# A change to a kernel

A Trainium2 kernel in raw Bass. Each change is traced through the code before it is run; then its result is given, and at the end why.

## The inputs

From the reference program:

~~~python
kernel_name = 'mk_conv_attn_hybrid_d2_conv_nchw96_f8f633'
~~~

The reference program's inputs, by name, type and shape:

~~~text
x: float32 [8, 96, 64, 64]
L0_conv_ln1_g: float32 [96]
L0_conv_ln1_b: float32 [96]
L0_conv_skip_scale: float32 [96]
L0_conv_ln2_g: float32 [96]
L0_conv_ln2_b: float32 [96]
L0_conv_skip_scale2: float32 [96]
L0_conv_in_proj_w: float32 [384, 96]
L0_conv_conv2d_w: float32 [192, 1, 3, 3]
L0_conv_conv2d_b: float32 [192]
L0_conv_x_proj_w: float32 [4, 38, 192]
L0_conv_dt_projs_w: float32 [4, 192, 6]
L0_conv_dt_projs_b: float32 [4, 192]
L0_conv_A_logs: float32 [768, 16]
L0_conv_Ds: float32 [768]
L0_conv_out_norm_g: float32 [192]
L0_conv_out_norm_b: float32 [192]
L0_conv_out_proj_w: float32 [96, 192]
L0_conv_cab_w1: float32 [32, 96, 3, 3]
L0_conv_cab_b1: float32 [32]
L0_conv_cab_w2: float32 [96, 32, 3, 3]
L0_conv_cab_b2: float32 [96]
L0_conv_ca_w1: float32 [3, 96, 1, 1]
L0_conv_ca_b1: float32 [3]
L0_conv_ca_w2: float32 [96, 3, 1, 1]
L0_conv_ca_b2: float32 [96]
L1_attn_Wqkv: float32 [96, 288]
L1_attn_bqkv: float32 [288]
L1_attn_Wff: float32 [96, 96]
L1_attn_bff: float32 [96]
L1_ffn_W1: float32 [384, 96]
L1_ffn_b1: float32 [384]
L1_ffn_W2: float32 [96, 384]
L1_ffn_b2: float32 [96]
~~~

## The kernel

This version passes the check below. Parts that the changes do not touch are left out, as marked.

~~~python
import concourse.bass as bass
import numpy as np
from concourse import mybir
from contextlib import ExitStack
F32 = mybir.dt.float32
BF16 = mybir.dt.bfloat16
F16 = mybir.dt.float16
F8 = mybir.dt.float8e5
ALU = mybir.AluOpType
ACT = mybir.ActivationFunctionType
AX_X = mybir.AxisListType.X
NB, C, H, W = 8, 96, 64, 64
L = H * W
DI = 2 * C
DA = 128
DR = DI - DA
NS = 16
RANK = 6
XR3 = 3 * (RANK + 2 * NS)
NDIR = 4
GROUPS = 32
HEADS = 6
HD = C // HEADS
HID = 4 * C
MT = HID // 128
SQ3 = 3
EPS = 1e-5
CH = 512
NCH = L // CH
RPC = CH // W
SC = 1024
NSC = L // SC
PAD = W + 2
CRR = 16
CRC = CRR * W
CONVR = H // CRR
SLOTS = 2
CREDIT = 4
RING = 6
CRING = 4
LAG = 4
PRE_AT = 3
Y_AT = 2
LN_EXP_SET = 6
def column_map():
    at, cols = 0, {}
# ... lines 47 to 57 left out
def phase_columns():
    at, cols = 0, {}
    for name, shape in (("w_in", (512,)), ("w_x3", (NDIR, 3, XR3)), ("cab1", (3, C)), ("cab2", (3, C))):
        cols[name] = (at, shape)
        at += int(np.prod(shape))
    return cols, at
def setup_columns():
    at, cols = 0, {}
    for name, shape in (("conv_w", (9,)), ("a_log", (6, NS)), ("ds", (2, NDIR)), ("dt_w", (8, 128)), ("sel", (2, NS)), ("w1_t", (HID,)), ("w2_t", (MT, C))):
        cols[name] = (at, shape)
        at += int(np.prod(shape))
    return cols, at
def build(nc, x, weights, phase_weights, setup_weights, out, gate_dram, gn_dram):
# ... lines 71 to 75 left out
    def put(name, shape, dt):
        size = int(np.prod(shape[1:])) * (4 if dt == F32 else 2 if dt in (BF16, F16) else 1)
        t = nc.alloc_sbuf_tensor_at(name, shape, dt, offset=place[0])
        place[0] += (size + 31) // 32 * 32
        return t
# ... lines 81 to 94 left out
    def at(name, shape, dt, offset):
        return nc.alloc_sbuf_tensor_at(name, shape, dt, offset=base + offset)
    KB16 = L * 4
    B0 = 6 * KB16
    PADB = (PAD * PAD * 4 + 31) // 32 * 32
    B1, B2, C0 = B0 + PADB, B0 + 2 * PADB, B0 + 3 * PADB
    def big(name, slot, parts=128):
        return at(name, [parts, L], F32, slot)
    def col(name, p=128, i=None):
        first, shape = cols[name]
        ap = wt[0:p, first:first + int(np.prod(shape))]
        if len(shape) == 2:
            ap = ap.rearrange("p (a b) -> p a b", a=shape[0])
        if len(shape) == 3:
            ap = ap.rearrange("p (a b c) -> p a b c", a=shape[0], b=shape[1])
        return ap if i is None else ap[:, i:i + 1]
    def phase_col(t, name, p=128):
        first, shape = pcols[name]
        first -= post_col if first >= post_col else x3_col if first >= x3_col else 0
        ap = t[0:p, first:first + int(np.prod(shape))]
        if len(shape) == 2:
            ap = ap.rearrange("p (a b) -> p a b", a=shape[0])
        if len(shape) == 3:
            ap = ap.rearrange("p (a b c) -> p a b c", a=shape[0], b=shape[1])
        return ap
    def scol(t, name, p=128):
        first, shape = scols[name]
        ap = t[0:p, first:first + int(np.prod(shape))]
        return ap.rearrange("p (a b) -> p a b", a=shape[0]) if len(shape) == 2 else ap
# ... lines 124 to 146 left out
    def scan_buf(name, ring=None):
        first = [next(scan_place) for _ in range(ring or 1)][0]
        return at(name, [128, SC] if ring is None else [128, ring, SC], F32, first)
# ... lines 150 to 188 left out
    with ExitStack() as ctx:
        ps2 = [ctx.enter_context(nc.psum_tensor(f"ps{i}", [128, SC], F32)) for i in range(4)]
# ... lines 191 to 196 left out
        scan_init pre_mm dt_abs dt_exp dt_ln dt_relu dt_back dt_low dt_log delta_ready du_ready
        b_mm c_mm decayed c_copied dbu_ready scanned carried weighted summed y_taken
        back_in yr_mm yr_copied on_mean_mm on_centered on_squared on_var_mm on_log on_rsqrt on_unit on_affine
        gated out_mm x1_ready ln2_mean_mm ln2_centered ln2_squared ln2_var_mm ln2_log ln2_rsqrt ln2_unit
# ... lines 201 to 206 left out
        S = {n: ctx.enter_context(nc.semaphore(n)) for n in names}
# ... lines 208 to 210 left out
        def load_x(sp, b, nat_in, tok_in):
            sp.dma_start(x_nat[:, :], xv[bass.ds(b, 1)].rearrange("a c l -> (a c) l")).then_inc(nat_in, 16)
            with sp.Fori(0, GROUPS) as g:
                sp.dma_start(x_tok[:, bass.ds(g, 1), :].rearrange("p a c -> p (a c)"),
                             xt[bass.ds(b * GROUPS + g, 1)].rearrange("a p c -> (a p) c")).then_inc(tok_in, 16)
        with nc.Block() as block:
            @block.sync
            def _(sp):
                sp.dma_start(wt[:, :], weights).then_inc(S["w_loaded"], 16)
                sp.dma_start(setup[:, :], setup_weights).then_inc(S["w_loaded"], 16)
                load_x(sp, 0, S["w_loaded"], S["w_loaded"])
                sp.wait_ge(S["w_loaded"], 48 + 16 * GROUPS)
            @block.scalar
            def _(act):
                act.wait_ge(S["w_loaded"], 48 + 16 * GROUPS)
                nc.scalar.activation(a_neg[:, :, :], scol(setup, "a_log"), ACT.Exp).then_inc(S["setup_act"], 1)
# ... lines 227 to 253 left out
        def ln_exp_tables(act):
            act.add_instruction(mybir.InstLoadActFuncSet(name=nc.get_next_instruction_name(),
                                                         act_func_set_id=LN_EXP_SET, ins=[], outs=[]))
        def sl(j):
            return slice(j * CH, (j + 1) * CH) if isinstance(j, int) else bass.ds(j * CH, CH)
        def rows(j, by=0):
            return slice(j * RPC + by, j * RPC + by + RPC) if isinstance(j, int) else bass.ds(j * RPC + by, RPC)
        def rc(ap):
            return ap.rearrange("p (r w) -> p r w", w=W)
        def staggered(*stages):
            for t in range(NCH + max(lag for lag, _ in stages)):
                for lag, stage in sorted(stages, key=lambda s: -s[0]):
                    if 0 <= t - lag < NCH:
                        stage(t - lag)
        def wait_free(eng, freed, j, slots=1):
            if j >= slots:
                eng.wait_ge(freed, j - slots + 1)
        def ln_sum(pe, j, src, ready, bank, freed, done):
            pe.wait_ge(ready, j + 1)
            wait_free(pe, freed, j)
            pe.matmul(bank[0:C, :], col("ones_c", C), src[0:C, sl(j)], start=True, stop=True).then_inc(done, 1)
        def ln_center(dve, j, src, bank, mean_mm, cen, centered):
            dve.wait_ge(mean_mm, j + 1)
            dve.tensor_tensor(cen[:, sl(j)], src[0:C, sl(j)], bank[0:C, :], ALU.subtract).then_inc(centered, 1)
        def ln_square(act, j, cen, centered, sq, squared):
            act.wait_ge(centered, j + 1)
            act.activation(sq[:, sl(j)], cen[:, sl(j)], ACT.Square).then_inc(squared, 1)
        def ln_root(act, j, bank, var_mm, root, logged, done, p=C):
            act.wait_ge(var_mm, j + 1)
            act.activation(root[:, sl(j)], bank[0:p, :], ACT.Ln, bias=col("eps", p)).then_inc(logged, 1)
            act.wait_ge(logged, j + 1)
            act.activation(root[:, sl(j)], root[:, sl(j)], ACT.Exp, scale=-0.5).then_inc(done, 1)
        def ln_unit(dve, j, cen, root, rooted, unit, done):
            dve.wait_ge(rooted, j + 1)
            dve.tensor_tensor(unit[0:C, sl(j)], cen[:, sl(j)], root[:, sl(j)], ALU.mult).then_inc(done, 1)
# ... lines 289 to 292 left out
                def _(sp):
                    sp.dma_start(w_in_sb[:, :], phase_weights[:, 0:x3_col]).then_inc(S["w_in_in"], 16)
                    sp.wait_ge(S["gn_ready"], NCH)
                    sp.dma_start(gn_dram, gn_t[:, :]).then_inc(S["gn_stored"], 16)
                @block.gpsimd
                def _(pool):
                    for i in range(2):
                        pool.memset(pad[i][:, :, :], 0.0).then_inc(S["pads_zero"], 1)
# ... lines 301 to 309 left out
                    def affine(j):
                        act.wait_ge(S["ln1_unit"], j + 1)
                        act.activation(cen1[:, sl(j)], cen1[:, sl(j)], ACT.Identity, bias=col("ln1", C, 1),
                                       scale=col("ln1", C, 0)).then_inc(S["ln1_ready"], 1)
                    def z_out(j):
                        act.wait_ge(S["za_mm"], j + 1)
                        act.copy(gate_a[:, sl(j)], bank["za"]).then_inc(S["za_out"], 1)
                        act.wait_ge(S["zr_mm"], j + 1)
                        act.copy(gate_r[:, sl(j)], bank["zr"][0:DR, :]).then_inc(S["zr_out"], 1)
# ... lines 319 to 342 left out
                    def normalise(j):
                        four = lambda ap: ap.rearrange("p (g t) -> p g t", g=4)
                        scale = gn_small[:, 4 * j:4 * j + 4].unsqueeze(2).broadcast_to([C, 4, 128])
                        shift = gn_small[:, 32 + 4 * j:36 + 4 * j].unsqueeze(2).broadcast_to([C, 4, 128])
                        dve.wait_ge(S["x_turned"], j + 1)
                        dve.tensor_tensor(four(gn_t[:, sl(j)]), four(bank[f"turn{j % 2}"][0:C, :]), scale, ALU.mult)\
                           .then_inc(S["gn_scaled"], 1)
                        dve.wait_ge(S["gn_scaled"], j + 1)
                        dve.tensor_tensor(four(gn_t[:, sl(j)]), four(gn_t[:, sl(j)]), shift, ALU.add)\
                           .then_inc(S["gn_ready"], 1)
                    def x_out(j):
                        if j == 0:
                            dve.wait_ge(S["pads_zero"], 2)
                        dve.wait_ge(S["xi_mm"], j + 1)
                        dve.tensor_copy(pad[0][:, rows(j, 1), 1:W + 1], rc(bank["xi"])).then_inc(S["xi_out"], 1)
                        dve.wait_ge(S["xr_mm"], j + 1)
                        dve.tensor_copy(pad[1][:, rows(j, 1), 1:W + 1], rc(bank["xr"])).then_inc(S["xr_out"], 1)
# ... lines 360 to 376 left out
                    def turn(j):
                        wait_free(pe, S["gn_scaled"], j, 2)
                        for q in range(4):
                            mm = pe.transpose(bank[f"turn{j % 2}"][0:C, q * 128:(q + 1) * 128], x_tok[:, 4 * j + q, :],
                                              col("ident"))
                        mm.then_inc(S["x_turned"], 1)
                    def in_proj(j):
                        pe.wait_ge(S["ln1_ready"], j + 1)
                        for name, lo, hi_ in (("xi", 0, 128), ("xr", 128, 256), ("za", 256, 384), ("zr", 384, 512)):
                            wait_free(pe, S[name + "_out"], j)
                            pe.matmul(bank[name], w_in[:, lo:hi_], cen1[:, sl(j)], start=True, stop=True)\
                              .then_inc(S[name + "_mm"], 1)
# ... lines 389 to 397 left out
                def _(sp):
                    sp.dma_start(w_x3_sb[:, :], phase_weights[:, x3_col:post_col]).then_inc(S["w_x3_in"], 16)
                    sp.wait_ge(S["gates_ready"], NCH)
                    sp.dma_start(gate_dram[0:DA, :], gate_a[:, :]).then_inc(S["gates_stored"], 16)
                    sp.dma_start(gate_dram[DA:DI, :], gate_r[:, :]).then_inc(S["gates_stored"], 16)
                    sp.wait_ge(S["gates_stored"], 32)
                    sp.wait_ge(S["gn_stored"], 16)
# ... lines 405 to 411 left out
                                mm = pe.matmul(ps[0][s], conv_diag[:, t, :],
                                               pad[0][:, rows(j, t // 3), t % 3:t % 3 + W],
                                               start=(t == 0), stop=(t == 8))
                            mm.then_inc(S["conv_mm"], 1)
                    pe.wait_ge(S["u_ready"], NCH + SLOTS)
                    pe.wait_ge(S["ur_ready"], CONVR)
                    pe.wait_ge(S["w_x3_in"], 16)
                    for k in range(NDIR):
                        with pe.Fori(0, NCH // SLOTS) as pair_of:
                            for s in range(SLOTS):
                                j = pair_of * SLOTS + s
                                by_col = ua[:, :].rearrange("p (h w) -> p w h", w=W)[:, rows(j), :]
                                pe.wait_ge(S["xp_rest"], k * NCH + j + 1)
                                o = ps[2][s][0:XR3, :]
                                pe.matmul(o, phase_col(w_x3_sb, "w_x3")[:, k, 0, :], ua[:, sl(j)], start=True, stop=False)
                                pe.matmul(rc(o), phase_col(w_x3_sb, "w_x3")[:, k, 1, :], by_col, start=False, stop=False)
                                pe.matmul(o, phase_col(w_x3_sb, "w_x3")[:, k, 2, :], ur[:, sl(j)],
                                          start=False, stop=True).then_inc(S["xp_mm"], 1)
                @block.scalar
                def _(act):
                    act.sem_inc(S["u_ready"], SLOTS)
                    with act.Fori(0, NCH // SLOTS) as pair_of:
                        for s in range(SLOTS):
                            j = pair_of * SLOTS + s
                            act.wait_ge(S["conv_mm"], j + 1)
                            act.activation(ua[:, sl(j)], ps[0][s], ACT.Silu, bias=col("conv_b", 128, 0))\
                               .then_inc(S["u_ready"], 1)
                            act.activation(gate_a[:, sl(j)], gate_a[:, sl(j)], ACT.Silu)
                            act.activation(gate_r[:, sl(j)], gate_r[:, sl(j)], ACT.Silu)\
                               .then_inc(S["gates_ready"], 1)
                        act.wait_ge(S["conv_r"], 9 * pair_of + 9)
                        part = bass.ds(pair_of * CRC, CRC)
                        act.activation(ur[0:DR, part], conv_acc[0:DR, part], ACT.Silu,
                                       bias=col("conv_b", 128, 1)[0:DR, :])
                        turned = ur[DR:128, :].rearrange("p (w h) -> p h w", h=H)[:, bass.ds(pair_of * CRR, CRR), :]
                        act.activation(turned, rc(conv_acc[DR:128, part]), ACT.Silu,
                                       bias=col("conv_b", 128, 1)[DR:128, :]).then_inc(S["ur_ready"], 1)
                    act.wait_ge(S["gates_stored"], 32)
                    act.wait_ge(S["gn_stored"], 16)
                    for k in range(NDIR):
                        with act.Fori(0, NCH // SLOTS) as pair_of:
                            for s in range(SLOTS):
                                j = pair_of * SLOTS + s
                                act.wait_ge(S["xp_mm"], k * NCH + j + 1)
                                act.copy(hi[:, sl(j)], ps[2][s][0:XR3, :]).then_inc(S["xp_hi"], 1)
                                act.wait_ge(S["xp_rest"], k * NCH + j + 1 + SLOTS)
                                act.copy(mid[:, sl(j)], rest[:, sl(j)]).then_inc(S["xp_mid"], 1)
                @block.vector
                def _(dve):
                    with dve.Fori(0, CONVR) as j:
                        acc = rc(conv_acc[:, bass.ds(j * CRC, CRC)])
                        for t in range(9):
                            tap = pad[1][:, bass.ds(j * CRR + t // 3, CRR), t % 3:t % 3 + W]
                            weight = col("conv_wr")[:, t:t + 1]
                            if t == 0:
                                dve.tensor_scalar(acc, tap, weight, None, ALU.mult).then_inc(S["conv_r"], 1)
                            else:
                                dve.wait_ge(S["conv_r"], 9 * j + t)
                                dve.scalar_tensor_tensor(acc, tap, weight, acc, ALU.mult, ALU.add)\
                                   .then_inc(S["conv_r"], 1)
                    dve.sem_inc(S["xp_rest"], SLOTS)
                    for k in range(NDIR):
                        with dve.Fori(0, NCH // SLOTS) as pair_of:
                            for s in range(SLOTS):
                                j = pair_of * SLOTS + s
                                dve.wait_ge(S["xp_hi"], k * NCH + j + 1)
                                dve.scalar_tensor_tensor(rest[:, sl(j)], hi[:, sl(j)], col("minus_ab", XR3, 0),
                                                         ps[2][s][0:XR3, :], ALU.mult, ALU.add)\
                                   .then_inc(S["xp_rest"], 1)
                                dve.wait_ge(S["xp_mid"], k * NCH + j + 1)
                                dve.scalar_tensor_tensor(parts[:, k, sl(j)], mid[:, sl(j)], col("minus_ab", XR3, 1),
                                                         rest[:, sl(j)], ALU.mult, ALU.add).then_inc(S["xp_ready"], 1)
        def scan():
            pb, pc, py = ps2[0:2], ps2[2], ps2[3]
            def chunk_at(eng, T, c):
                if isinstance(c, int):
                    return c if T < 3 else NSC - 1 - c
                return eng.snap(c if T < 3 else c * -1 + (NSC - 1))
            def span(first, n):
                return slice(first, first + n) if isinstance(first, int) else bass.ds(first, n)
            def chunk(t, T, at):
                if T % 3 == 1:
                    return t[:, :].rearrange("p (h w) -> p w h", w=W)[:, span(at * (SC // H), SC // H), :]
                return t[:, span(at * SC, SC)]
            def like(t, T):
                return t.rearrange("p (w h) -> p w h", h=H) if T % 3 == 1 else t
            def part_cols(at, k, q):
                return parts[:, k, span(at * SC + q * CH, CH)]
            def each_chunk(body, eng):
                for T in range(6):
                    body(T, 0, (T - 1, NSC - 1) if T > 0 else None, (T, 1))
                    with eng.Fori(1, NSC - 1) as c:
                        body(T, c, (T, c - 1), (T, c + 1))
                    body(T, NSC - 1, (T, NSC - 2), (T + 1, 0) if T < 5 else None)
            with nc.Block() as block:
                @block.tensor
                def _(pe):
                    pe.sem_inc(S["summed"], CREDIT)
                    def spread(T, at, bank, kind, n):
                        for q in range(2):
                            mm = pe.matmul(bank[:, q * CH:(q + 1) * CH], sel[:, T % 3, n, :],
                                           part_cols(at, 2 * (T // 3) + kind, q), start=True, stop=True)
                        return mm
                    def pre_dt(T, at):
                        ways = [(2 * (T // 3) + T % 3,) * 2] if T % 3 < 2 else \
                            [(2 * (T // 3) + h, 4 + 2 * (T // 3) + h) for h in range(2)]
                        for q in range(2):
                            for i, (k, w) in enumerate(ways):
                                for p in range(3):
                                    mm = pe.matmul(pc[:, q * CH:(q + 1) * CH], dt_w[:, p, w, :],
                                                   part_cols(at, k, q), start=(i == 0 and p == 0),
                                                   stop=(i == len(ways) - 1 and p == 2))
                        mm.then_inc(S["pre_mm"], 1)
                    def add_up(g, n):
                        if n == 0:
                            pe.wait_ge(S["y_taken"], g + CREDIT)
                        pe.wait_ge(S["weighted"], g * NS + n + 1 + CREDIT)
                        for q in range(2):
                            mm = pe.matmul(py[:, q * CH:(q + 1) * CH], col("ident"),
                                           state[:, n % RING, q * CH:(q + 1) * CH],
                                           start=(n == 0), stop=(n == NS - 1))
                        mm.then_inc(S["summed"], 1)
                    def steps(T, c, previous, following):
                        g = c + T * NSC
                        at = chunk_at(pe, T, c)
                        for n in range(NS):
                            pe.wait_ge(S["dbu_ready"], g * NS + n - 1 + CREDIT)
                            spread(T, at, pb[n % 2], 0, n).then_inc(S["b_mm"], 1)
                            pe.wait_ge(S["c_copied"], g * NS + n + CREDIT)
                            if n == 0 or n == PRE_AT + 1 and following:
                                pe.wait_ge(S["dt_relu"], g + 1 + (n > 0))
                            spread(T, at, pc, 1, n).then_inc(S["c_mm"], 1)
                            if n >= LAG:
                                add_up(g, n - LAG)
                            elif previous:
                                add_up(g - 1, NS + n - LAG)
                            if n == PRE_AT and following:
                                next_at = chunk_at(pe, *following)
                                pe.wait_ge(S["c_copied"], g * NS + n + 1 + CREDIT)
                                pre_dt(following[0], next_at)
                    pre_dt(0, 0)
                    each_chunk(steps, pe)
                    for n in range(NS - LAG, NS):
                        add_up(6 * NSC - 1, n)
                @block.scalar
                def _(act):
                    ln_exp_tables(act)
                    act.sem_inc(S["c_copied"], CREDIT)
                    act.sem_inc(S["decayed"], CREDIT)
                    def softplus_1(T, g):
                        bias = col("dt_b", 128, T)
                        act.wait_ge(S["pre_mm"], g + 1)
                        act.wait_ge(S["dt_low"], g + CREDIT)
                        act.activation(zexp[:, :], pc[:, :], ACT.Abs, bias=bias).then_inc(S["dt_abs"], 1)
                        act.wait_ge(S["delta_ready"], g + CREDIT)
                        act.activation(relu_v[:, :], pc[:, :], ACT.Relu, bias=bias).then_inc(S["dt_relu"], 1)
                    def softplus_2(g):
                        act.wait_ge(S["dt_abs"], g + 1)
                        act.activation(zexp[:, :], zexp[:, :], ACT.Exp, scale=-1.0).then_inc(S["dt_exp"], 1)
                    def softplus_3(g):
                        act.wait_ge(S["dt_exp"], g + 1)
                        act.activation(log_z[:, :], zexp[:, :], ACT.Ln, bias=col("one")).then_inc(S["dt_ln"], 1)
                    def steps(T, c, previous, following):
                        g = c + T * NSC
                        for n in range(NS):
                            if n == 0:
                                act.wait_ge(S["delta_ready"], g + 1 + CREDIT)
                            act.wait_ge(S["scanned"], g * NS + n - 1 + CREDIT)
                            act.activation(decay[:, n % 2, :], delta[:, :], ACT.Exp,
                                           scale=a_neg[:, T, n:n + 1]).then_inc(S["decayed"], 1)
                            act.wait_ge(S["c_mm"], g * NS + n + 1)
                            act.wait_ge(S["weighted"], g * NS + n + 1 - CRING + CREDIT)
                            act.copy(c_sb[:, n % CRING, :], pc[:, :]).then_inc(S["c_copied"], 1)
                            if following:
                                if n == PRE_AT:
                                    softplus_1(following[0], g + 1)
                                if n == PRE_AT + 1:
                                    softplus_2(g + 1)
                                if n == PRE_AT + 2:
                                    softplus_3(g + 1)
                    softplus_1(0, 0)
                    softplus_2(0)
                    softplus_3(0)
                    each_chunk(steps, act)
                @block.vector
                def _(dve):
                    for q in ("scanned", "carried", "dbu_ready", "y_taken", "delta_ready"):
                        dve.sem_inc(S[q], CREDIT)
                    def u_of(T, at):
                        return chunk(ur if T % 3 == 2 else ua, T, at)
                    def carry_on(T, g, n):
                        last = SC - 1 if T < 3 else 0
                        dve.wait_ge(S["scanned"], g * NS + n + 1 + CREDIT)
                        dve.tensor_copy(carry[:, n:n + 1], state[:, n % RING, last:last + 1])\
                            .then_inc(S["carried"], 1)
                    def log_1(g):
                        dve.wait_ge(S["dt_exp"], g + 1)
                        dve.wait_ge(S["dt_log"], g + CREDIT)
                        dve.tensor_scalar(zback[:, :], zexp[:, :], 1.0, -1.0, ALU.add, ALU.add)\
                            .then_inc(S["dt_back"], 1)
                    def inputs(T, at, g):
                        dve.wait_ge(S["dt_log"], g + 1 + CREDIT)
                        dve.wait_ge(S["decayed"], g * NS + CREDIT)
                        dve.tensor_tensor(delta[:, :], relu_v[:, :], log_z[:, :], ALU.add)\
                           .then_inc(S["delta_ready"], 1)
                        dve.wait_ge(S["delta_ready"], g + 1 + CREDIT)
                        dve.wait_ge(S["dbu_ready"], g * NS + CREDIT)
                        dve.tensor_tensor(like(du[:, :], T), like(delta[:, :], T), u_of(T, at), ALU.mult)\
                           .then_inc(S["du_ready"], 1)
                    def take_y(T, at, g):
                        y = chunk(yr if T % 3 == 2 else ya, T, at)
                        dve.wait_ge(S["summed"], g * NS + NS + CREDIT)
                        dve.wait_ge(S["y_taken"], g + CREDIT)
                        if T in (0, 2):
                            d = d_sum[:, 0:1] if T == 0 else d_sum[:, 1:2]
                            dve.scalar_tensor_tensor(y, u_of(T, at), d, py[:, :], ALU.mult, ALU.add)\
                               .then_inc(S["y_taken"], 1)
                        else:
                            dve.tensor_tensor(y, y, like(py[:, :], T), ALU.add).then_inc(S["y_taken"], 1)
                    def steps(T, c, previous, following):
                        g = c + T * NSC
                        before = (previous[0], chunk_at(dve, *previous)) if previous else None
                        after = (following[0], chunk_at(dve, *following)) if following else None
                        way = slice(None, None, 1 if T < 3 else -1)
                        if isinstance(c, int) and c == 0:
                            dve.wait_ge(S["scanned"], g * NS + CREDIT)
                            dve.memset(carry[:, :], 0.0).then_inc(S["scan_init"], 1)
                            dve.wait_ge(S["scan_init"], T + 1)
                        dve.wait_ge(S["du_ready"], g + 1)
                        for n in range(NS):
                            dve.wait_ge(S["b_mm"], g * NS + n + 1)
                            dve.wait_ge(S["scanned"], g * NS + n - 1 + CREDIT)
                            dve.tensor_tensor(dbu[:, n % 2, :], pb[n % 2][:, :], du[:, :], ALU.mult)\
                               .then_inc(S["dbu_ready"], 1)
                            if n > 0:
                                carry_on(T, g, n - 1)
                            dve.wait_ge(S["decayed"], g * NS + n + 1 + CREDIT)
                            if n >= RING:
                                dve.wait_ge(S["summed"], g * NS + n - RING + 1 + CREDIT)
                            elif n < NS % RING:
                                dve.wait_ge(S["summed"], g * NS + n - NS % RING + 1 + CREDIT)
                            dve.wait_ge(S["carried"], g * NS + n - 1 + CREDIT)
                            dve.wait_ge(S["dbu_ready"], g * NS + n + 1 + CREDIT)
                            dve.tensor_tensor_scan(state[:, n % RING, way], decay[:, n % 2, way], dbu[:, n % 2, way],
                                                   carry[:, n:n + 1], ALU.mult, ALU.add).then_inc(S["scanned"], 1)
                            if n == Y_AT and before:
                                take_y(*before, g - 1)
                            if n == PRE_AT + 2 and after:
                                log_1(g + 1)
                        carry_on(T, g, NS - 1)
                        if after:
                            inputs(*after, g + 1)
                    log_1(0)
                    inputs(0, 0, 0)
                    each_chunk(steps, dve)
                    take_y(5, 0, 6 * NSC - 1)
                @block.gpsimd
                def _(pool):
                    pool.sem_inc(S["weighted"], CREDIT)
                    pool.sem_inc(S["dt_low"], CREDIT)
                    pool.sem_inc(S["dt_log"], CREDIT)
                    def log_2(g):
                        pool.wait_ge(S["dt_back"], g + 1)
                        pool.tensor_tensor(zback[:, :], zexp[:, :], zback[:, :], ALU.subtract)\
                            .then_inc(S["dt_low"], 1)
                    def log_3(g):
                        pool.wait_ge(S["dt_low"], g + 1 + CREDIT)
                        pool.wait_ge(S["dt_ln"], g + 1)
                        pool.tensor_tensor(log_z[:, :], log_z[:, :], zback[:, :], ALU.add)\
                            .then_inc(S["dt_log"], 1)
                    def steps(T, c, previous, following):
                        g = c + T * NSC
                        for n in range(NS):
                            pool.wait_ge(S["carried"], g * NS + n + 1 + CREDIT)
                            pool.wait_ge(S["c_copied"], g * NS + n + 1 + CREDIT)
                            pool.tensor_tensor(state[:, n % RING, :], state[:, n % RING, :], c_sb[:, n % CRING, :],
                                               ALU.mult).then_inc(S["weighted"], 1)
                            if following and n == PRE_AT + 4:
                                log_2(g + 1)
                            if following and n == PRE_AT + 6:
                                log_3(g + 1)
                    log_2(0)
                    log_3(0)
                    each_chunk(steps, pool)
        def post_a(img):
            bank = dict(zip(("yr", "on_mean", "on_var", "out", "ln2_mean", "ln2_var", "cab1_0", "cab1_1"),
                            sum(ps, [])))
            with nc.Block() as block:
                @block.sync
                def _(sp):
                    sp.dma_start(gate_a2[:, :], gate_dram[0:DA, :]).then_inc(S["back_in"], 16)
                    sp.dma_start(gate_r2[:, :], gate_dram[DA:DI, :]).then_inc(S["back_in"], 16)
                    sp.dma_start(gn_2[:, :], gn_dram).then_inc(S["back_in"], 16)
                    sp.dma_start(post_w[:, :], phase_weights[:, post_col:n_pcols]).then_inc(S["post_w_in"], 16)
                    sp.wait_ge(S["x1_ready"], NCH)
                    sp.dma_start(x_nat2[:, :], img(xv)).then_inc(S["x_back"], 16)
                @block.tensor
                def _(pe):
                    first = cols["ident"][0] + DR
                    hi_ = wt[:, first:first + 128]
                    def fold(j):
                        turned = yr[:, :].rearrange("p (w h) -> p h w", h=H)[:, rows(j), :]
                        wait_free(pe, S["yr_copied"], j)
                        pe.matmul(bank["yr"], col("ident"), yr[:, sl(j)], start=True, stop=False)
                        pe.matmul(rc(bank["yr"]), hi_, turned, start=False, stop=True).then_inc(S["yr_mm"], 1)
                    def sum_192(j, a, r, name, ready, freed, done):
                        pe.wait_ge(ready, j + 1)
                        wait_free(pe, freed, j)
                        pe.matmul(bank[name], col("ones_di"), a[:, sl(j)], start=True, stop=False)
                        pe.matmul(bank[name], col("ones_di", DR), r[:, sl(j)],
                                  start=False, stop=True).then_inc(done, 1)
                    def out_proj(j):
                        pe.wait_ge(S["gated"], j + 1)
                        wait_free(pe, S["x1_ready"], j)
                        pe.matmul(bank["out"][0:C, :], col("w_out")[:, 0, :], ya[:, sl(j)], start=True, stop=False)
                        pe.matmul(bank["out"][0:C, :], col("w_out", DR)[:, 1, :], yrc[:, sl(j)],
                                  start=False, stop=True).then_inc(S["out_mm"], 1)
                    staggered((0, fold),
                              (1, lambda j: sum_192(j, ya, yrc, "on_mean", S["yr_copied"], S["on_centered"],
                                                    S["on_mean_mm"])),
                              (2, lambda j: sum_192(j, sqa, sqr, "on_var", S["on_squared"], S["on_log"],
                                                    S["on_var_mm"])),
                              (4, out_proj),
                              (5, lambda j: ln_sum(pe, j, x1, S["x1_ready"], bank["ln2_mean"], S["ln2_centered"],
                                                   S["ln2_mean_mm"])),
                              (6, lambda j: ln_sum(pe, j, sq2, S["ln2_squared"], bank["ln2_var"], S["ln2_log"],
                                                   S["ln2_var_mm"])))
                    pe.wait_ge(S["post_w_in"], 16)
                    pe.wait_ge(S["cpad_zero"], 2)
                    def cab1(j):
                        pe.wait_ge(S["ln2_ready"], min(j + 2, NCH))
                        wait_free(pe, S["sides_out"], j, 2)
                        for t in range(3):
                            mm = pe.matmul(bank[f"cab1_{j % 2}"][0:C, :], phase_col(post_w, "cab1", C)[:, t, :],
                                           cpad[:, rows(j, t), :], start=(t == 0), stop=(t == 2))
                        mm.then_inc(S["cab1_mm"], 1)
                    def cab1_sum(j):
                        pe.wait_ge(S["side_zero"], 2)
                        pe.wait_ge(S["sides_out"], j + 1)
                        wait_free(pe, S["gelu_out"], j, 2)
                        pe.matmul(ps[2][j % 2][0:C, :], col("shifts", C), side[:, sl(j)],
                                  start=True, stop=True).then_inc(S["side_mm"], 1)
                    def cab2(j):
                        pe.wait_ge(S["gelu_out"], min(j + 2, NCH))
                        wait_free(pe, S["cb_out"], j, 2)
                        for t in range(3):
                            mm = pe.matmul(ps[0][j % 2][0:C, :], phase_col(post_w, "cab2", C)[:, t, :],
                                           hs[:, rows(j, t), :], start=(t == 0), stop=(t == 2))
                        mm.then_inc(S["cab2_mm"], 1)
                    staggered((0, cab1), (1, cab1_sum), (3, cab2))
                    pe.wait_ge(S["pooled"], NCH + 1)
                    pe.matmul(ps[1][0][0:SQ3, 0:1], col("ca1", C), small[0:C, 16:17], start=True, stop=True)\
                      .then_inc(S["ca1_mm"], 1)
                    pe.wait_ge(S["ca1_out"], 1)
                    pe.matmul(ps[1][1][0:C, 0:1], col("ca2", SQ3), small[0:SQ3, 17:18], start=True, stop=True)\
                      .then_inc(S["ca2_mm"], 1)
                @block.scalar
                def _(act):
                    ln_exp_tables(act)
                    def yr_copy(j):
                        act.wait_ge(S["yr_mm"], j + 1)
                        act.copy(yrc[:, sl(j)], bank["yr"][0:DR, :]).then_inc(S["yr_copied"], 1)
                    def on_square(j):
                        act.wait_ge(S["on_centered"], j + 1)
                        act.activation(sqa[:, sl(j)], ya[:, sl(j)], ACT.Square)
                        act.activation(sqr[:, sl(j)], yrc[:, sl(j)], ACT.Square).then_inc(S["on_squared"], 1)
                    def on_affine(j):
                        act.wait_ge(S["on_unit"], j + 1)
                        act.activation(ya[:, sl(j)], ya[:, sl(j)], ACT.Identity, bias=col("on")[:, 0, 1:2],
                                       scale=col("on")[:, 0, 0:1])
                        act.activation(yrc[:, sl(j)], yrc[:, sl(j)], ACT.Identity, bias=col("on", DR)[:, 1, 1:2],
                                       scale=col("on", DR)[:, 1, 0:1]).then_inc(S["on_affine"], 1)
                    def ln2_affine(j):
                        act.wait_ge(S["ln2_unit"], j + 1)
                        act.activation(cpad[:, rows(j, 1), :], rc(cen2[:, sl(j)]), ACT.Identity,
                                       bias=col("ln2", C, 1), scale=col("ln2", C, 0)).then_inc(S["ln2_ready"], 1)
                    staggered((0, yr_copy), (1, on_square),
                              (2, lambda j: ln_root(act, j, bank["on_var"], S["on_var_mm"], rs, S["on_log"],
                                                    S["on_rsqrt"], 128)),
                              (3, on_affine),
                              (5, lambda j: ln_square(act, j, cen2, S["ln2_centered"], sq2, S["ln2_squared"])),
                              (6, lambda j: ln_root(act, j, bank["ln2_var"], S["ln2_var_mm"], rs2, S["ln2_log"],
                                                    S["ln2_rsqrt"])),
                              (7, ln2_affine))
                    act.wait_ge(S["hs_zero"], 1)
                    def gelu(j):
                        act.wait_ge(S["side_mm"], j + 1)
                        for i in range(3):
                            dst, src = (slice(1, W), slice(0, W - 1)) if i == 0 else \
                                (slice(0, W), slice(0, W)) if i == 1 else (slice(0, W - 1), slice(1, W))
                            last = act.activation(hs[32 * i:32 * i + 32, rows(j, 1), dst],
                                                  rc(ps[2][j % 2][32 * i:32 * i + 32, :])[:, :, src],
                                                  ACT.Gelu, bias=col("cab1_b")[32 * i:32 * i + 32, :])
                        last.then_inc(S["gelu_out"], 1)
                    def cab2_out(j):
                        act.wait_ge(S["cab2_mm"], j + 1)
                        act.activation(cb[:, sl(j)], ps[0][j % 2][0:C, :], ACT.Identity,
                                       bias=col("cab2_b", C)).then_inc(S["cb_out"], 1)
                    staggered((1, gelu), (3, cab2_out))
                    act.wait_ge(S["ca1_mm"], 1)
                    act.activation(small[0:SQ3, 17:18], ps[1][0][0:SQ3, 0:1], ACT.Relu, bias=col("ca1_b", SQ3),
                                   scale=1.0 / L).then_inc(S["ca1_out"], 1)
                    act.wait_ge(S["ca2_mm"], 1)
                    act.activation(small[0:C, 18:19], ps[1][1][0:C, 0:1], ACT.Sigmoid,
                                   bias=col("ca2_b", C)).then_inc(S["ca_ready"], 1)
                @block.gpsimd
                def _(pool):
                    pool.wait_ge(S["gated"], NCH)
                    pool.memset(cpad[:, 0:1, :], 0.0).then_inc(S["cpad_zero"], 1)
                    pool.memset(cpad[:, H + 1:H + 2, :], 0.0).then_inc(S["cpad_zero"], 1)
                    pool.memset(hs[:, :, :], 0.0).then_inc(S["hs_zero"], 1)
                @block.vector
                def _(dve):
                    def on_center(j):
                        dve.wait_ge(S["on_mean_mm"], j + 1)
                        dve.tensor_tensor(ya[:, sl(j)], ya[:, sl(j)], bank["on_mean"], ALU.subtract)
                        dve.tensor_tensor(yrc[:, sl(j)], yrc[:, sl(j)], bank["on_mean"][0:DR, :], ALU.subtract)\
                           .then_inc(S["on_centered"], 1)
                    def on_unit(j):
                        dve.wait_ge(S["on_rsqrt"], j + 1)
                        dve.tensor_tensor(ya[:, sl(j)], ya[:, sl(j)], rs[:, sl(j)], ALU.mult)
                        dve.tensor_tensor(yrc[:, sl(j)], yrc[:, sl(j)], rs[0:DR, sl(j)], ALU.mult)\
                           .then_inc(S["on_unit"], 1)
                    def gate(j):
                        if j == 0:
                            dve.wait_ge(S["back_in"], 48)
                        dve.wait_ge(S["on_affine"], j + 1)
                        dve.tensor_tensor(ya[:, sl(j)], ya[:, sl(j)], gate_a2[:, sl(j)], ALU.mult)
                        dve.tensor_tensor(yrc[:, sl(j)], yrc[:, sl(j)], gate_r2[:, sl(j)], ALU.mult)\
                           .then_inc(S["gated"], 1)
                    def skip(j):
                        dve.wait_ge(S["out_mm"], j + 1)
                        dve.scalar_tensor_tensor(x1[:, sl(j)], gn_2[:, sl(j)], col("skip", C), bank["out"][0:C, :],
                                                 ALU.mult, ALU.add).then_inc(S["x1_ready"], 1)
                    staggered((1, on_center), (3, on_unit), (3, gate), (4, skip),
                              (5, lambda j: ln_center(dve, j, x1, bank["ln2_mean"], S["ln2_mean_mm"], cen2,
                                                      S["ln2_centered"])),
                              (7, lambda j: ln_unit(dve, j, cen2, rs2, S["ln2_rsqrt"], cen2, S["ln2_unit"])))
                    dve.wait_ge(S["x_back"], 16)
                    with dve.Fori(0, NCH) as j:
                        dve.scalar_tensor_tensor(x1[:, sl(j)], x1[:, sl(j)], col("skip2", C), x_nat2[:, sl(j)],
                                                 ALU.mult, ALU.add).then_inc(S["x1_skipped"], 1)
                    dve.wait_ge(S["ln2_var_mm"], NCH)
                    side_rows = side[:, :].rearrange("p (r w) -> p r w", w=W)
                    dve.memset(side_rows[0:32, :, 0:1], 0.0).then_inc(S["side_zero"], 1)
                    dve.memset(side_rows[64:96, :, W - 1:W], 0.0).then_inc(S["side_zero"], 1)
                    def sides(j):
                        dve.wait_ge(S["cab1_mm"], j + 1)
                        for i in range(3):
                            dst, src = (slice(1, W), slice(0, W - 1)) if i == 0 else \
                                (slice(0, W), slice(0, W)) if i == 1 else (slice(0, W - 1), slice(1, W))
                            last = dve.tensor_copy(rc(side[32 * i:32 * i + 32, sl(j)])[:, :, dst],
                                                   rc(bank[f"cab1_{j % 2}"][32 * i:32 * i + 32, :])[:, :, src])
                        last.then_inc(S["sides_out"], 1)
                    def pool_sum(j):
                        dve.wait_ge(S["cb_out"], j + 1)
                        dve.tensor_reduce(small[0:C, 20 + j:21 + j], cb[:, sl(j)], AX_X, ALU.add)\
                           .then_inc(S["pooled"], 1)
# ... lines 870 to 878 left out
                def _(sp):
                    load_x(sp, sp.snap((b + 1) % NB), S["x_nat_in"], S["x_tok_in"])
                    with sp.Fori(0, 4) as i:
                        sp.wait_ge(S["y_ready"], (i + 1) * 2)
                        sp.dma_start(img(ov)[:, bass.ds(i * 2 * CH, 2 * CH)], x3[:, bass.ds(i * 2 * CH, 2 * CH)])\
                          .then_inc(S["stored"], 16)
                    sp.wait_ge(S["stored"], 64)
                    sp.wait_ge(S["x_nat_in"], 16)
                    sp.wait_ge(S["x_tok_in"], 16 * GROUPS)
# ... lines 888 to 899 left out
                    def kv_sum(j):
                        pe.wait_ge(S["kv_copied"], 2 * j + 2)
                        for t in range(4 * j, 4 * j + 4):
                            mm = pe.matmul(bank["kvt"][0:C, 0:C], kv[:, t, C:2 * C], kv[:, t, 0:C],
                                           start=(t == 0), stop=(t == GROUPS - 1))
                        if j == NCH - 1:
                            mm.then_inc(S["kvt_mm"], 1)
# ... lines 907 to 919 left out
                    def attend(j):
                        wait_free(pe, S["x3_ready"], j)
                        pe.matmul(bank["attn"][0:C, :], f_sb[:, :], tn[:, sl(j)], start=True, stop=True)\
                          .then_inc(S["attn_mm"], 1)
                    def hidden(j):
                        pe.wait_ge(S["q1_ready"], j + 1)
                        for m in range(MT):
                            wait_free(pe, S["h_half"], j * MT + m, MT)
                            pe.matmul(bank[f"h{m}"], w1_q[:, m * 128:(m + 1) * 128], q1[:, j % 2, :],
                                      start=True, stop=True).then_inc(S["h_mm"], 1)
                    def back(j):
                        pe.wait_ge(S["h_quant"], j + 1)
                        wait_free(pe, S["y_half"], j)
                        for m in range(MT):
                            mm = pe.matmul(bank["y"][0:C, :], w2_q[:, m, :], h8[:, j % 2, m, :],
                                           start=(m == 0), stop=(m == MT - 1))
                        mm.then_inc(S["y_mm"], 1)
# ... lines 937 to 945 left out
                    def kv_copy(j):
                        for i in (2 * j, 2 * j + 1):
                            act.wait_ge(S["kv_mm"], i + 1)
                            act.copy(kv[:, 2 * i:2 * i + 2, :],
                                     bank[f"kv{i % 2}"][:, 0:4 * C].rearrange("p (t c) -> p t c", t=2))\
                               .then_inc(S["kv_copied"], 1)
# ... lines 952 to 957 left out
                    def half(j):
                        if j >= 2:
                            act.wait_ge(S["h_biased"], j - 1)
                        for m in range(MT):
                            act.wait_ge(S["h_mm"], j * MT + m + 1)
                            act.copy(h16[:, j % 2, m, :], bank[f"h{m}"]).then_inc(S["h_half"], 1)
                    def quantise(j):
                        act.wait_ge(S["h_biased"], j + 1)
                        if j >= 2:
                            act.wait_ge(S["y_mm"], j - 1)
                        act.activation(h8[:, j % 2, :, :], h16b[:, j % 2, :, :], ACT.Copy, saturate=False)\
                           .then_inc(S["h_quant"], 1)
                    def y_half(j):
                        act.wait_ge(S["y_mm"], j + 1)
                        if j >= 2:
                            act.wait_ge(S["y_biased"], j - 1)
                        act.copy(y16[:, j % 2, :], bank["y"][0:C, :]).then_inc(S["y_half"], 1)
# ... lines 975 to 979 left out
                def _(pool):
                    pool.memset(tn[C:C + 1, :], 1.0).then_inc(S["tn_one"], 1)
                @block.vector
                def _(dve):
                    def weigh(j):
                        if j == 0:
                            dve.wait_ge(S["ca_ready"], 1)
                            dve.wait_ge(S["x1_skipped"], NCH)
                        dve.scalar_tensor_tensor(x1[:, sl(j)], cb[:, sl(j)], small[0:C, 18:19], x1[:, sl(j)],
                                                 ALU.mult, ALU.add).then_inc(S["x2_ready"], 1)
# ... lines 990 to 999 left out
                    def attended(j):
                        dve.wait_ge(S["attn_mm"], j + 1)
                        dve.tensor_tensor(x3[:, sl(j)], x2[:, sl(j)], bank["attn"][0:C, :], ALU.add)\
                           .then_inc(S["x3_ready"], 1)
                    def quantised_input(j):
                        dve.wait_ge(S["t2_rsqrt"], j + 1)
                        if j >= 2:
                            dve.wait_ge(S["h_mm"], (j - 1) * MT)
                        dve.tensor_tensor(q1[:, j % 2, :], cen3[:, sl(j)], rs3[:, sl(j)], ALU.mult,
                                          saturate=False).then_inc(S["q1_ready"], 1)
                    def bias_relu(j):
                        if j >= 2:
                            dve.wait_ge(S["h_quant"], j - 1)
                        for m in range(MT):
                            dve.wait_ge(S["h_half"], j * MT + m + 1)
                            last = dve.tensor_scalar(h16b[:, j % 2, m, :], h16[:, j % 2, m, :], b1_q[:, m:m + 1],
                                                     0.0, ALU.add, ALU.max)
                        last.then_inc(S["h_biased"], 1)
                    def finish(j):
                        dve.wait_ge(S["y_half"], j + 1)
                        dve.tensor_scalar(y16b[:, j % 2, :], y16[:, j % 2, :], b2_q[:, 0:1], None, ALU.add)\
                           .then_inc(S["y_biased"], 1)
                        dve.wait_ge(S["y_biased"], j + 1)
                        dve.tensor_tensor(x3[:, sl(j)], x3[:, sl(j)], y16b[:, j % 2, :], ALU.add)\
                           .then_inc(S["y_ready"], 1)
# ... lines 1025 to 1029 left out
            def img(ap):
                return ap[bass.ds(b, 1)].rearrange("a c l -> (a c) l")
# ... lines 1032 to 1038 left out
                def _(sp):
                    for n in names:
                        sp.sem_clear(S[n])
def pack(inputs):
# ... lines 1043 to 1049 left out
    def put(name, value, p0=0):
        t, (first, shape) = (wt, cols[name]) if name in cols else (wp, pcols[name]) if name in pcols else \
            (ws, scols[name])
        value = _np.asarray(value)
        t[p0:p0 + value.shape[0], first:first + int(_np.prod(shape))] = value.reshape(value.shape[0], -1)
    g = {k[len("L0_conv_"):] if k.startswith("L0_conv_") else k: _np.asarray(v) for k, v in inputs.items()}
    cat = _np.concatenate
    wi = g["in_proj_w"].T
# ... lines 1058 to 1071 left out
    for k in range(NDIR):
        half = slice(DR * (k % 2), DR * (k % 2) + DR)
        T, TR = 3 * (k // 2) + k % 2, 3 * (k // 2) + 2
# ... lines 1075 to 1137 left out
def kernel(**inputs):
# ... lines 1139 to 1142 left out
    nc = _bacc.Bacc("TRN2", target_bir_lowering=False, num_devices=1)
    wt, wp, ws = pack(inputs)
    arrays = {"x": _np.ascontiguousarray(inputs["x"]), "weights": wt, "phase_weights": wp, "setup_weights": ws}
    aps = [nc.dram_tensor(k, a.shape, _mybir.dt.from_np(a.dtype), kind="ExternalInput").ap() for k, a in arrays.items()]
    out = nc.dram_tensor("out", (NB, C, H, W), F32, kind="ExternalOutput").ap()
    gates = nc.dram_tensor("gates", (DI, L), F32, kind="Internal").ap()
    gn = nc.dram_tensor("gn", (C, L), F32, kind="Internal").ap()
# ... lines 1150 to 1153 left out
~~~

## The check

Each version is built for the chip and then run in the instruction-level simulator with its race detector on. The run must end, and the outputs must be finite and agree with the reference within bounds. A version can fail by a data race, a semaphore race, a deadlock, NaN or inf, wrong values, a read of memory that it has not written, or a refusal by the build. The simulator fills memory that was never written with NaN and refuses most reads of bytes that still belong to an earlier tile.

## Change 1, to the kernel above

~~~diff
--- before.py
+++ after.py
@@ -609,11 +609,12 @@
                         dve.wait_ge(S["dt_log"], g + CREDIT)
                         dve.tensor_scalar(zback[:, :], zexp[:, :], 1.0, -1.0, ALU.add, ALU.add)\
                             .then_inc(S["dt_back"], 1)
-                    def inputs(T, at, g):
+                    def next_delta(g):
                         dve.wait_ge(S["dt_log"], g + 1 + CREDIT)
                         dve.wait_ge(S["decayed"], g * NS + CREDIT)
                         dve.tensor_tensor(delta[:, :], relu_v[:, :], log_z[:, :], ALU.add)\
                            .then_inc(S["delta_ready"], 1)
+                    def next_du(T, at, g):
                         dve.wait_ge(S["delta_ready"], g + 1 + CREDIT)
                         dve.wait_ge(S["dbu_ready"], g * NS + CREDIT)
                         dve.tensor_tensor(like(du[:, :], T), like(delta[:, :], T), u_of(T, at), ALU.mult)\
@@ -645,6 +646,8 @@
                                .then_inc(S["dbu_ready"], 1)
                             if n > 0:
                                 carry_on(T, g, n - 1)
+                            if n == NS - 1 and after:
+                                next_delta(g + 1)
                             dve.wait_ge(S["decayed"], g * NS + n + 1 + CREDIT)
                             if n >= RING:
                                 dve.wait_ge(S["summed"], g * NS + n - RING + 1 + CREDIT)
@@ -660,9 +663,10 @@
                                 log_1(g + 1)
                         carry_on(T, g, NS - 1)
                         if after:
-                            inputs(*after, g + 1)
+                            next_du(*after, g + 1)
                     log_1(0)
-                    inputs(0, 0, 0)
+                    next_delta(0)
+                    next_du(0, 0, 0)
                     each_chunk(steps, dve)
                     take_y(5, 0, 6 * NSC - 1)
                 @block.gpsimd
~~~

### Trace

1. The diff, hunk by hunk.
   - Hunk 1 splits `inputs(T, at, g)` into `next_delta(g)`, which writes `delta` from `relu_v` and `log_z` and increments `delta_ready`, and `next_du(T, at, g)`, which writes `du` from `delta` and increments `du_ready`.
   - Hunk 2 calls `next_delta(g + 1)` at n = 15, after dbu 15 and `carry_on(T, g, 14)`, before the waits of scan 15.
   - Hunk 3 leaves `next_du` after `carry_on(T, g, NS - 1)`, and starts with `next_delta(0)`, `next_du(0, 0, 0)`.

   No shape, bank or allocation changes.

2. Could the early write of `delta` hit ACT's decay 15, which still reads the old `delta`? `next_delta(1)` in chunk 0 runs `dve.wait_ge(S["decayed"], g * NS + CREDIT)` with g = 1, so the threshold is 20. ACT credits 4, then adds one per decay; the sixteenth, n = 15, makes 20. The increment hangs on that activation, so it means completion. In a middle chunk, g = 10, `next_delta(11)` waits for 180 = 4 + 11*16, again decay 15 of chunk 10. The write follows every old read on ACT.

3. The other reader of `delta` is DVE's own `du` product for chunk g. `dve.wait_ge(S["du_ready"], g + 1)` at the head of `steps` has already seen that product complete, so this WAR closes with a semaphore, without leaning on queue order.

4. Can the new position deadlock? DVE at n = 15 of chunk 0 now waits for `dt_log` >= 6 and `decayed` >= 20, with scan 15 not issued.
   - Decay 15 waits `scanned` >= 0 + 15 - 1 + 4 = 18, that is scans 0 to 13. Scan 14 is already issued.
   - In front of it on ACT is copy 14: `weighted` >= 14 + 1 - 4 + 4 = 15, that is products 0 to 10, and `c_mm` >= 15.
   - PE's c_mm 14 needs `dbu_ready` >= 17 (dbu 0 to 12) and `c_copied` >= 18 (copies 0 to 13). The `add_up(9)` ahead of it needs product 9, which needs `carried` 14.

   All come from DVE steps up to 14. The old code already required `decayed` >= 20 at this point for scan 15.

5. `dt_log` >= 6 comes from Pool's `log_3(1)` at n = 9, after `log_2(1)` at n = 7. `log_2` needs `dt_back` from `log_1(1)`, issued by DVE at n = 5; `log_3` needs `dt_ln` from ACT at n = 5. Neither depends on DVE's n = 15, and Pool's products 0 to 9 need carries 0 to 9 and copies 0 to 9. No cycle appears.

6. `delta_ready` now rises earlier; what does that release? ACT at n = 0 of chunk 1 waits 1 + 1 + 4 = 6, then `scanned` >= 16 - 1 + 4 = 19, scans 0 to 14. It writes `decay[:, 0, :]`, last read by scan 14: ordered. Decay n = 1 waits 20, so scan 15 is done with slot 1. These waits were formerly implied by DVE order, and still stand by number.

7. The early decays can carry `decayed` to 21 before scan 15's wait for 20. Only ACT adds to it after its own credit, in order, so the twentieth count is always decay 15 and an overshoot harms nothing.

8. `relu_v` and `log_z` are rewritten for chunk 2 only in chunk 1: `softplus_1` waits `delta_ready` >= 2 + 4 = 6, the delta of chunk 1, and `softplus_3` follows it on ACT. The inputs are fresh: `log_z` by `dt_log`; relu precedes `dt_exp` and `dt_ln` in ACT's FIFO, and `log_3` waits `dt_ln`. That chain into the delta is untouched.

9. `next_du(1)` waits `delta_ready` >= 1 + 1 + 4 = 6, so the same-engine RAW has the semaphore that the Trainium skill's VectorE page asks for. It also waits `dbu_ready` >= 20, so dbu 15 has read the old `du`. Scan 15 and the carry read neither buffer.

10. Ends of the loops: at start `next_delta(0)` waits `dt_log` >= 5 and `decayed` >= 4, met by Pool and ACT's credit. For T = 5, c = 3, `following` is None, so neither half runs. Across T (g = 3 to 4) `after` is a tuple, so both halves run once and counts stay at one per chunk. In the `Fori` body g is a register expression, as it was for `inputs(*after, g + 1)`.

11. Buffer placement in lines 124 to 188 is left out, but `delta` was live throughout the scan before, so its lifetime gains no new neighbour. Operands and engine are as before; all start at partition 0.

12. Forecast: a pass. The riskiest access is the early overwrite of `delta` while chunk g is still in progress; `dve.wait_ge(S["decayed"], g * NS + CREDIT)` closes it, and ACT's `scanned` wait covers the earlier decays it releases.

Verdict before the run: it passes the check (chance of passing: 96 in 100).

### Result

The version failed with a data race.

~~~text
RaceCondition: Single-core race (core 0)
WRITE(carry_61) without proper synchronization with prior op WRITE(carry_61) which is DVE instruction #397, but this WRITE is only synchronized with DVE instructions through #396.
Prior Instruction I-7640 : DVE TensorCopy wait:S[scanned]>=68 out=[dt.float32@carry_61_set+15:[[16, 128], [1, 1]]] in=[dt.float32@state_92_set+4095:[[6144, 128], [1, 1]]]  update:S[carried]++1
Current Instruction I-7645 : DVE Memset wait:S[scanned]>=68 out=[dt.float32@carry_61_set:[[16, 128], [1, 16]]] mode=Const constant=0  update:S[scan_init]++1
~~~

## Trying a fix

The message names two DVE writes of `carry`: the copy into column 15, instruction #397, and the `memset` that starts T = 1, synchronised only through #396. At g = 4 the memset's `scanned` threshold is 4 * 16 + 4 = 68. That proves scan 15 of chunk 3 complete, but not the copy behind it, which itself waits for that 68 and increments `carried`. Formerly `inputs` issued `delta` after `carry_on(T, g, NS - 1)` and waited for its `delta_ready`, which covered the older copy too. Moving `next_delta` ahead of scan 15 removed that cover; `next_du`'s waits count older work, and the `du_ready` wait stands below the memset. The repair must wait for all carries of the earlier chunks, directly before the memset, the only whole-buffer writer.

~~~diff
--- before.py
+++ after.py
@@ -637,4 +637,5 @@
                         if isinstance(c, int) and c == 0:
                             dve.wait_ge(S["scanned"], g * NS + CREDIT)
+                            dve.wait_ge(S["carried"], g * NS + CREDIT)
                             dve.memset(carry[:, :], 0.0).then_inc(S["scan_init"], 1)
                             dve.wait_ge(S["scan_init"], T + 1)
~~~

At g = 4 the new wait asks for `carried` >= 68: four credits and 64 copies, the last being the one named. At T = 0 the credit alone meets 4. Only DVE increments `carried` and the copy is already issued, so no cycle arises. Inside a T, the `du_ready` wait covers carry 15 before any scan. The early `delta` keeps its place. The remaining risk is another ordering that the old `delta_ready` wait supplied; the printed buffers show none. Chance of passing: 94 in 100.

The patched version passed the check.

The run confirms that the added `carried` wait closes the reported race under this check; the patched version was not run on a chip. It cures the fault and keeps the early `delta`. It gives up nothing of the change, since the wait acts at the start of each T alone. The older `scanned` wait beside it is now redundant, because each carry copy waits for its own scan. No other place to mend shows in the printed lines.

## Why change 1 failed

The checker's message supplies the rule: issue order on DVE does not by itself order two writes, while a wait on a later DVE compute instruction also covers the earlier ones. Before the change, the late `delta` add and the wait on it protected the reset of `carry`.

On a chip the outcome is unsettled: the VectorE page's stale case is a same-engine read-after-write, removed by one intervening DVE op. Here the `du` product intervenes between two writes.

The trace in hindsight. No step visited the `carry` memset. Step 10 crossed T ("g = 3 to 4") but only counted that "both halves run once"; it did not ask what the move took away from the code at that boundary. Step 9 came nearest, noting that "Scan 15 and the carry read neither buffer", which looks at `delta` and `du` alone. Step 3 was careful not to rely on queue order, yet that test was never applied to `carry`.

The unchecked assumption was that the wait on `delta_ready` protects only `delta`. The printed lines showed the gap: the wait before `dve.memset(carry[:, :], 0.0)` names `scanned`, while the last writer of `carry` increments `carried`. Step 12 forecast a pass, which the run refuted, and named the early overwrite of `delta` as the riskiest access. Its closure in step 2 holds, and the fault lay in a buffer that the diff does not name; the patched version adds the wait there.

To carry over. When an instruction moves earlier in one engine's stream and the wait on it stays behind, list every earlier same-engine access that this wait covered incidentally. For each, check that the next conflicting access still follows a wait or an explicit drain that covers it, especially a reset at a loop boundary.
